# A change to a kernel

A Trainium2 kernel in raw Bass. Each change is traced through the code before it is run; then its result is given, and at the end why.

## The inputs

From the reference program:

~~~python
kernel_name = 'mk_adaln_attn_ffn_d1_seqx_r8_9083c5'
~~~

The reference program's inputs, by name, type and shape:

~~~text
x: float32 [64, 32, 128]
cond_1024: float32 [64, 128]
mask_Bx1x1xS_ff0: float32 [64, 1, 1, 32]
L0_cond_c_attn_w: float32 [128, 384]
L0_cond_c_attn_b: float32 [384]
L0_cond_c_proj_w: float32 [128, 128]
L0_cond_c_proj_b: float32 [128]
L0_cond_uk_w: float32 [128, 128]
L0_cond_uk_b: float32 [128]
L0_cond_uv_w: float32 [128, 128]
L0_cond_uv_b: float32 [128]
L0_attn_q_proj_w: float32 [128, 128]
L0_attn_k_proj_w: float32 [128, 128]
L0_attn_v_proj_w: float32 [128, 128]
L0_attn_b_proj_w: float32 [4, 128]
L0_attn_q_conv_w: float32 [128, 4]
L0_attn_k_conv_w: float32 [128, 4]
L0_attn_v_conv_w: float32 [128, 4]
L0_attn_fir_short_w: float32 [4, 32, 7]
L0_attn_fir_long_w: float32 [4, 32, 31]
L0_attn_alpha: float32 [4, 1]
L0_attn_gmix_w1: float32 [256, 128]
L0_attn_gmix_b1: float32 [256]
L0_attn_gmix_w2: float32 [16, 256]
L0_attn_gmix_b2: float32 [16]
L0_attn_o_norm_w: float32 [32]
L0_attn_o_proj_w: float32 [128, 128]
L0_cond2_WQ_w: float32 [128, 1024]
L0_cond2_WQ_b: float32 [1024]
L0_cond2_WK_w: float32 [128, 1024]
L0_cond2_WK_b: float32 [1024]
L0_cond2_WV_w: float32 [128, 1024]
L0_cond2_WV_b: float32 [1024]
L0_cond2_WO_w: float32 [1024, 128]
L0_cond2_WO_b: float32 [128]
L0_ffn_router_w: float32 [8, 128]
L0_ffn_router_b: float32 [8]
L0_ffn_fc1_w: float32 [8, 512, 128]
L0_ffn_fc1_b: float32 [8, 512]
L0_ffn_fc2_w: float32 [8, 128, 512]
L0_ffn_fc2_b: float32 [8, 128]
L0_ffn_layer_scale: float32 [8, 128]
~~~

## The kernel

This version passes the check below. Parts that the changes do not touch are left out, as marked.

~~~python
import numpy as np
import concourse.bass as bass
from concourse import mybir
from contextlib import ExitStack
NB, L, D = 64, 32, 128
N = NB * L
P = 128
T = N // P
J = P // L
CH = 4
NC = N // CH
H1, D1 = 16, 8
# ... lines 13 to 22 left out
TH, NH = T // 2, N // 2
# ... lines 24 to 47 left out
def program(nc, xT, w, cst, mask, fc1, fc2, xscr, yscr, nscr, vscr, uscr, zscr, out):
# ... lines 49 to 53 left out
    with ctx:
# ... lines 55 to 198 left out
        for half in range(2):
            USES += [(half, n, c) for n in "vkq" for c in range(2)] + [(half, n, 0) for n in ("vt0", "vt1", "beta", "nk", "nq")]
            USES += [(half, "gn", h) for h in range(H2)] + [(half, "ga", h) for h in range(H2)]
# ... lines 202 to 216 left out
        def _(sp):
# ... lines 218 to 261 left out
            for e in range(E + 1):
                if e < E:
                    if e >= 2:
                        sp.wait_ge(d_xt, e - 1)
                    for s, (a, b) in enumerate(RPARTS):
                        sp.dma_start(XG[0:b - a, e % 2, s, :], xscr[e * CAP + a:e * CAP + b, :]).then_inc(d_xg[e % 2], 16)
                if e >= 1:
                    sp.wait_ge(d_yts, e)
                    for s, (a, b) in enumerate(RPARTS):
# ... lines 271 to 276 left out
        def _(pool):
# ... lines 278 to 286 left out
                               cs("hm16").rearrange("p (o h) -> p o h", o=1).broadcast_to([P, NB, H1]), ALU.mult).then_inc(s_vie, 1)
            pool.wait_ge(s_am, 16 * J)
            pool.tensor_tensor(Mk[:, :, :], Mk[:, :, :], cs("nonc").rearrange("p (o k) -> p o k", o=1).broadcast_to([P, T, K1]), ALU.add).then_inc(s_mk, 1)
            hm4 = cs("hm4").rearrange("p (o h u) -> p o h u", o=1, u=1).broadcast_to([P, G1, 4, K1])
            def expand(t):
                if t % 4 == 0:
                    pool.wait_ge(s_k00, 16 * (t // 4 + 1))
                    pool.wait_ge(s_ksw, 16 * (t // 4 + 1))
                if t >= 2:
                    pool.wait_ge(a_s, t - 1)
                pool.tensor_tensor(Kx[:, t % 2], K0[:, :, t % TH, :].rearrange("p g (o k) -> p g o k", o=1).broadcast_to([P, G1, 4, K1]),
                                   hm4, ALU.mult).then_inc(a_kx, 1)
            def repeat(t):
                pool.wait_ge(s_x[t // 4], 16)
                if t >= 1:
                    pool.wait_ge(a_v, t)
                pool.tensor_copy(Xr, XT[:, t * P:(t + 1) * P].rearrange("p (j o n) -> p j o n", j=J, o=1).broadcast_to([P, J, 4, L])).then_inc(a_xr, 1)
            def shift(t):
                pool.wait_ge(a_mx, t + 1)
                pool.tensor_tensor(S2[:, t % 2], S2[:, t % 2], mx1[:, t % 2].rearrange("p (h o) -> p h o", o=1).broadcast_to([P, H1, K1]),
                                   ALU.subtract).then_inc(a_s3, 1)
            def values(t):
                pool.wait_ge(a_vt, t + 1)
                if t >= 2:
# ... lines 311 to 323 stand in the diff
                    if i > 1:
                        pool.wait_ge(b_qa, 3 * half + i - 1)
                    pool.tensor_tensor(qkv3[0], qkv3[0], prod[i % 2], ALU.add).then_inc(b_qa, 1)
            def v_scaled(half):
                pool.wait_ge(b_coef, half + 1)
                for c in range(2):
                    await_freed(pool, half, f"vt{c}")
                if half:
                    pool.wait_ge(b_solved, 1)
                pool.tensor_tensor(VB, BR[:, :, 2].rearrange("p t h c -> p h t c"),
                                   cf1.rearrange("p h (t o) -> p h t o", o=1).broadcast_to([P, H2, TH, D2]), ALU.mult).then_inc(b_vb, 1)
            def couplings(half):
                for h in range(H2):
                    await_freed(pool, half, "gn", h)
                    pool.tensor_tensor(GN[:, h], GN[:, h], cf2[:, h].rearrange("p (t o) -> p t o", o=1).broadcast_to([P, TH, 64]), ALU.mult).then_inc(b_gsc, 1)
            def short_sum(half, a, b):
                for lag in range(a, b):
                    pool.wait_ge(b_fm, 7 * half + lag + 1)
                    if lag > 1:
                        pool.wait_ge(b_fa, 6 * half + lag - 1)
                    pool.tensor_tensor(fs[:, :, lag:L], fs[:, :, lag:L], prod[lag % 2][:, :, 0:L - lag], ALU.add).then_inc(b_fa, 1)
            def deviations(half):
                pool.wait_ge(b_st, half + 1)
                for t in range(TH):
                    pool.tensor_tensor(DV[:, t].rearrange("p r (h c) -> p (r h) c", h=H2), BR[:, t, 0:3].rearrange("p r h c -> p (r h) c"),
                                       mu[:, t, 0:3].rearrange("p r (h o) -> p (r h) o", o=1).broadcast_to([P, 12, D2]), ALU.subtract).then_inc(b_dev, 1)
            def mix(half):
                pool.wait_ge(b_wts, half + 1)
                for g in range(2):
                    v = BR[:, 4 * g:4 * g + 4, 0:1]
                    pool.tensor_tensor(v.rearrange("p t r h c -> p t (r h) c"), v.rearrange("p t r h c -> p t (r h) c"),
                                       gate[:, 4 * g:4 * g + 4, 0:1].rearrange("p t r (h o) -> p t (r h) o", o=1).broadcast_to([P, 4, H2, D2]), ALU.mult).then_inc(b_mixp, 1)
            def zero3():
                pool.wait_ge(a_h, T)
                pool.wait_ge(a_s, T)
                pool.memset(kx3, 0.0).then_inc(c_zero, 1)
                pool.memset(Zt, 0.0).then_inc(d_zt, 1)
            def shift3(t):
                pool.wait_ge(c_mx, t + 1)
                pool.tensor_tensor(Sc, Sc, mx3.rearrange("p (h o) -> p h o", o=1).broadcast_to([P, H3, K3]), ALU.subtract).then_inc(c_s3, 1)
            def diag3(t):
                pool.wait_ge(c_ptc, t + 1)
                if t >= 1:
# ... lines 367 to 391 stand in the diff
            pool.wait_ge(d_slot, 1)
            pool.wait_ge(d_xz, 16 * 6)
            pool.wait_ge(c_ytm, T)
            for s in range(2):
                for t in range(T):
                    pool.indirect_dma_start(out=xscr, out_offset=bass.IndirectOffsetOnAxis(ap=sI[:, s * T + t:s * T + t + 1], axis=0),
                                            in_=Y[:, t, :], in_offset=None).then_inc(d_sc, 16)
            for r in range(2):
                pool.wait_ge(d_yd[r], 16 * 3 * E // 2)
            pool.wait_ge(d_yz, 16)
            for t in range(T):
                for s in range(2):
                    pool.indirect_dma_start(out=YG[:, s, t, :], out_offset=None, in_=yscr,
                                            in_offset=bass.IndirectOffsetOnAxis(ap=gI[:, s * T + t:s * T + t + 1], axis=0)).then_inc(d_ga[t // 4], 16)
        @block.tensor
        def _(pe):
            mm = pe.matmul
            def q_proj(n):
                pe.wait_ge(s_x[n], 16)
                mm(bank(n if n < 2 else 6), wt("wqkv", 0, D), XT[:, n * NC:(n + 1) * NC], start=True, stop=True).then_inc(s_qp, 1)
            def k_proj(n):
                mm(bank(2 + n if n < 2 else 7), wt("wqkv", D, 2 * D), XT[:, n * NC:(n + 1) * NC], start=True, stop=True).then_inc(s_kp, 1)
            pe.wait_ge(s_w, 16)
            mm(bank(4, NB), wt("ukT"), wt("condT"), start=True, stop=True)
# ... lines 416 to 426 left out
            def image_values():
                pe.wait_ge(s_wb, 16)
                pe.wait_ge(s_z1, 4)
                for i, name in enumerate(("wk3", "wv3")):
# ... lines 431 to 460 left out
                for j in range(J):
                    ins = mm(PS[:, 3, j * P:(j + 1) * P], Xr[:, j].rearrange("p o n -> p (o n)"),
                             wt("wqkv", 2 * D, 3 * D), start=True, stop=True)
                ins.then_inc(a_v, 1)
            def turn(t):
                pe.wait_ge(a_pn, t + 1)
                pe.wait_ge(a_pie, t + 1)
                if t >= 1:
                    pe.wait_ge(a_pt, 2 * t)
                    pe.wait_ge(a_hs, t)
                for g in range(G1):
                    pe.transpose(PS[:, 2, g * P:(g + 1) * P], Pn1[:, g * P:(g + 1) * P], ident)
                pe.transpose(PS[0:64, 4, 0:P], Pie1[:, t % 2].rearrange("p j h -> p (j h)"), ident).then_inc(a_t, 1)
            def weigh(t):
                pe.wait_ge(a_pt, 2 * t + 2)
                pe.wait_ge(a_vx, t + 1)
                if t >= 1:
                    pe.wait_ge(a_at, t)
                for j in range(J):
                    for g in range(G1):
                        ins = mm(PS[32 * g:32 * g + 32, 5, 32 * j:32 * j + 32], Vx1[:, t % 2, j, 32 * g:32 * g + 32],
                                 PT1[:, t % 2, g, 32 * j:32 * j + 32], start=True, stop=True)
                ins.then_inc(a_pv, 1)
            def project(t):
# ... lines 485 to 491 stand in the diff
                        if n == 2:
                            pe.wait_ge(s_z2s, 2)
                        else:
                            pe.wait_ge(s_qsw, 48)
                            pe.wait_ge(s_ksw, 48)
                        q_proj(n)
# ... lines 498 to 503 stand in the diff
                if 1 <= t <= T:
                    turn(t - 1)
            def take(half, name, n=0):
                b, _, free, count = use(half, name, n)
                if count > 1:
                    pe.wait_ge(free, count - 1)
                return b
            def filled(ins, half, name, n=0):
                ins.then_inc(use(half, name, n)[1], 1)
            def proj(half):
                if half == 0:
                    pe.wait_ge(s_qsw, 64)
                    pe.wait_ge(s_ksw, 64)
                for i, name in ((2, "v"), (1, "k"), (0, "q")):
                    for c in range(2):
                        n = 2 * half + c
                        pe.wait_ge(a_hs, 4 * n + 4)
                        b = take(half, name, c)
                        filled(mm(bank(b), wt(name + "pT"), hT[:, n * NC:(n + 1) * NC], start=True, stop=True), half, name, c)
            def v_turn(half):
                pe.wait_ge(b_silu, 3 * half + 1)
                for c in range(2):
                    b = take(half, f"vt{c}")
                    for i in range(4):
# ... lines 528 to 551 left out
            def couplings(half):
                pe.wait_ge(b_silu, 3 * half + 3)
                gram(half, "gn", qkv[1], qkv[1])
            def readings(half):
                gram(half, "ga", qkv[1], qkv[0])
# ... lines 557 to 620 left out
                        o = 64 * (h % 2)
                        ins = mm(PS[o:o + 64, 4 + f, (h // 2) * 64:(h // 2 + 1) * 64], kt3[64 * f:64 * f + 64, 64 * h:64 * h + 64],
                                 PTd[64 * f:64 * f + 64, h].rearrange("p i q -> p (i q)"), start=True, stop=True)
                ins.then_inc(c_pv, 1)
            def keys3(t):
                pe.wait_ge(c_ks, 2 * t + 2)
                for c in range(C3):
                    ins = pe.transpose(PS[:, c // 4, (c % 4) * P:(c % 4 + 1) * P], kpl[:, c, :], ident)
                ins.then_inc(c_t, 1)
            def scores3(t):
                pe.wait_ge(c_kx, t + 1)
                if t >= 1:
                    pe.wait_ge(c_s1, 2 * t)
                for j in range(J):
                    for c in range(C3):
                        ins = mm(PS[32 * j:32 * j + 32, 2 + c // 4, (c % 4) * 68:(c % 4 + 1) * 68], qs[:, c, 32 * j:32 * j + 32],
                                 kx3[:, c, j].rearrange("p h k -> p (h k)"), start=True, stop=True)
                ins.then_inc(c_s, 1)
            def output3(t):
                pe.wait_ge(c_at, 2 * t + 2)
                mm(bank(4, P), Z2[:, t * P:(t + 1) * P], PiT3, start=True, stop=False)
                for c in range(C3):
                    ins = mm(bank(4, P), wt("wo3", c * P, (c + 1) * P), aT3[:, c, :], start=False, stop=(c == C3 - 1))
                ins.then_inc(c_y, 1)
            def turn3(t):
# ... lines 646 to 652 stand in the diff
                    if t >= 1:
                        pe.wait_ge(c_ts, 2 * t)
                    proj3(t, "wq3", c_q)
                    proj3(t, "wk3", c_k)
                if t >= 1:
                    image3(t - 1)
                    weigh3(t - 1)
# ... lines 660 to 665 stand in the diff
            image_values()
            for t in range(TH):
# ... lines 668 to 686 stand in the diff
            pe.wait_ge(d_oh, 1)
            ohf = OH[:, :, :, :].rearrange("p s t e -> p (s t e)")
            mm(bank(1, 2 * T * E), cs("before"), ohf, start=True, stop=True)
            mm(bank(2, 2 * T * E), cs("ones"), ohf, start=True, stop=True).then_inc(d_cum, 1)
            for c in range(CH):
                if c >= 1:
                    pe.wait_ge(d_x1s, c)
                for i in range(4):
                    t = 4 * c + i
                    ins = pe.transpose(bank(7, P, i * P), XT[:, t * P:(t + 1) * P], ident)
                ins.then_inc(d_x1t, 1)
            pe.wait_ge(d_slot, 1)
            pe.wait_ge(d_fw, 32)
            for e in range(E):
                pe.wait_ge(d_xg[e % 2], 16 * 3 * (e // 2 + 1))
                if e:
                    pe.wait_ge(d_xts, e)
                for s, (a, b) in enumerate(RPARTS):
                    ins = pe.transpose(bank(0, b - a, a), XG[0:b - a, e % 2, s, :], cs("ident")[0:b - a, 0:b - a])
                ins.then_inc(d_xt, 1)
                pe.wait_ge(d_xts, e + 1)
                for m in range(HC):
                    if e:
                        pe.wait_ge(d_f1s, HC * (e - 1) + m + 1)
                    mm(bank(1 + m, CAP), FW[:, e, 0, m * P:(m + 1) * P], XGT[:, e % 2], start=True, stop=True).then_inc(d_f1, 1)
# ... lines 712 to 720 left out
                for s, (a, b) in enumerate(RPARTS):
# ... lines 722 to 724 left out
        def _(act):
# ... lines 726 to 732 left out
                kps = bank(2 + n if n < 2 else 7).rearrange("p (t j n) -> p t j n", j=J, n=L)
                if n >= 2:
                    act.wait_ge(a_kx, 4 * (n - 1))
                s = 4 * (n % 2)
                for g in range(G1):
                    for j in range(J):
                        A(K0[32 * j:32 * j + 32, g, s:s + 4, 1:K1], kps[32 * g:32 * g + 32, :, j, :], ACT.Identity,
                          bias=wt("bk1")[32 * g:32 * g + 32]).then_inc(s_ksw, 1)
            def softexp(t):
                act.wait_ge(a_s3, t + 1)
                if t >= 2:
                    act.wait_ge(a_pie, t - 1)
                A(P1[:, t % 2].rearrange("p h k -> p (h k)"), S2[:, t % 2].rearrange("p h k -> p (h k)"), ACT.Exp).then_inc(a_p, 1)
            def turned(t):
                act.wait_ge(a_t, t + 1)
                if t >= 2:
                    act.wait_ge(a_pv, t - 1)
                A(PT1[:, t % 2].rearrange("p g n -> p (g n)"), bank(2), ACT.Copy).then_inc(a_pt, 1)
                if t >= 2:
                    act.wait_ge(a_h, t - 1)
                A(PiT1[0:64, t % 2], PS[0:64, 4, 0:P], ACT.Copy).then_inc(a_pt, 1)
            def weighed(t):
                act.wait_ge(a_pv, t + 1)
                A(aT1[:, t % 2], bank(5, P), ACT.Copy).then_inc(a_at, 1)
# ... lines 757 to 765 stand in the diff
                if 1 <= t <= T:
                    turned(t - 1)
                if t in (5, 8):
                    k_swizzle(2 if t == 5 else 3)
            def out_of_bank(dst, src, *u, func=ACT.Copy, **kw):
                freed(A(dst, src, func, **kw), *u)
            def inputs(half):
                act.wait_ge(b_pad, half + 1)
                for i, name in ((2, "v"), (1, "k"), (0, "q")):
                    for c in range(2):
                        b = await_full(act, half, name, c)
                        out_of_bank(pre[i][:, 16 * c:16 * c + 16, 3:PADW], bank(b).rearrange("p (b l) -> p b l", l=L), half, name, c)
            def v_rows_out(half):
                act.wait_ge(b_cv, 2 * half + 1)
                A(qkv[2], qkv[2], ACT.Silu).then_inc(b_silu, 1)
                act.wait_ge(b_cv, 2 * half + 2)
                A(qkv[1], qkv[1], ACT.Silu).then_inc(b_silu, 1)
                for c in range(2):
                    await_freed(act, half, "q", c)
                for i in range(4):
                    if i >= 3:
                        act.wait_ge(b_qa, 3 * half + i - 2)
                    A(prod[i % 2] if i else qkv3[0], pre[0][:, :, i:i + L], ACT.Copy, scale=wt("cwq", i, i + 1)).then_inc(b_qm, 1)
                for c in range(2):
# ... lines 790 to 802 left out
            def short_taps(half, a, b):
                for lag in range(a, b):
                    if lag >= 3:
                        act.wait_ge(b_fa, 6 * half + lag - 2)
                    if lag:
                        A(prod[lag % 2][:, :, 0:L - lag], qkv3[2][:, :, 0:L - lag], ACT.Copy, scale=wt("firs", 6 - lag, 7 - lag)).then_inc(b_fm, 1)
                    else:
                        A(fs, qkv3[2], ACT.Copy, scale=wt("firs", 6, 7)).then_inc(b_fm, 1)
            def gelus(half):
# ... lines 812 to 817 left out
            def rows_out(half):
# ... lines 819 to 822 left out
            def variances(half):
# ... lines 824 to 826 left out
            def delta_variance(half):
                for g in range(2):
                    act.wait_ge(b_dd, 2 * half + g + 1)
                    A(DD[:, 4 * g:4 * g + 4], DD[:, 4 * g:4 * g + 4], ACT.Square).then_inc(b_ddsq, 1)
                act.wait_ge(b_std, half + 1)
                A(sd, sd, ACT.Sqrt, scale=1.0 / (D2 - 1)).then_inc(b_stds, 1)
            def gate_exp(half):
                act.wait_ge(b_ee, half + 1)
                A(gate, gate, ACT.Exp).then_inc(b_exp, 1)
            def finish(half):
                act.wait_ge(b_mix, half + 1)
                A(OS, O, ACT.Square).then_inc(b_osq, 1)
                act.wait_ge(b_ors, 2 * half + 1)
                A(oms, oms, ACT.Sqrt).then_inc(b_ors, 1)
                for c in range(2):
                    b = await_full(act, half, "ot", c)
                    freed(A(OT[:, c * NC:(c + 1) * NC], bank(b), ACT.Copy, scale=wt("onw")), half, "ot", c)
            def project3s(t, dst, bias, ready, done):
                for c in range(C3):
                    if c % 4 == 0:
                        act.wait_ge(ready, 2 * t + 1 + c // 4)
                    ins = A(dst[:, c, :], PS[:, c // 4, (c % 4) * P:(c % 4 + 1) * P], ACT.Identity, bias=wt(bias, c, c + 1))
                    if c % 4 == 3:
                        ins.then_inc(done, 1)
            def softexp3(t):
                act.wait_ge(c_s3, t + 1)
                if t >= 1:
                    act.wait_ge(c_pie, t)
                A(P3.rearrange("p h k -> p (h k)"), Sc.rearrange("p h k -> p (h k)"), ACT.Exp).then_inc(c_p, 1)
            def image3s(t):
                act.wait_ge(c_pit, t + 1)
                A(PiT3, PS[0:64, 4, 0:P], ACT.Copy).then_inc(c_pits, 1)
            def keys3s(t):
                act.wait_ge(c_t, t + 1)
                for i in range(2):
                    A(kt3[:, 512 * i:512 * i + 512], bank(i), ACT.Copy).then_inc(c_ts, 1)
            def weighed3(t):
                act.wait_ge(c_pv, t + 1)
                for f in range(2):
                    A(aT3[:, :, 64 * f:64 * f + 64], bank(4 + f).rearrange("p (c n) -> p c n", c=C3), ACT.Copy).then_inc(c_at, 1)
            def out3(t):
                act.wait_ge(c_y, t + 1)
# ... lines 869 to 875 stand in the diff
                    project3s(t, qs, "bq3", c_q, c_qs)
                if t >= 1:
                    image3s(t - 1)
                if t < T:
                    if t >= 1:
                        act.wait_ge(c_kx, t)
                    project3s(t, kpl, "bk3", c_k, c_ks)
                if t >= 1:
# ... lines 884 to 889 stand in the diff
                    softexp3(t)
            for n in range(2):
                k_swizzle(n)
            for i in range(4):
                act.wait_ge(s_z1p, i + 1)
                A(Z1[:, 4 * i:4 * i + 4, :].rearrange("p t c -> p (t c)"), PS[0:64, 6 + i % 2, :], ACT.Copy).then_inc(s_z1, 1)
            act.wait_ge(s_wb, 16)
            act.wait_ge(s_ak, 1)
            for c in range(C3):
                A(ak3[:, c * NB:(c + 1) * NB], bank(6, NB, NB * c), ACT.Identity, bias=wt("bk3", c, c + 1))
            for c in range(C3):
                ins = A(av3[:, c * NB:(c + 1) * NB], bank(7, NB, NB * c), ACT.Identity, bias=wt("bv3", c, c + 1))
            ins.then_inc(s_ak3, 2)
            for t in range(TH):
                tile1(t)
                if t in (1, 3):
                    r = t // 2
                    act.wait_ge(s_z2p, r + 1)
# ... lines 908 to 931 stand in the diff
            A(LG, LG, ACT.Exp).then_inc(d_exps, 1)
            for e in range(E):
                for m in range(HC):
                    act.wait_ge(d_f1, HC * e + m + 1)
                    A(GH[:, e % 2, m], bank(1 + m, CAP), ACT.Gelu, bias=wt("fb1", e * HC + m, e * HC + m + 1)).then_inc(d_f1s, 1)
        @block.vector
        def _(dve):
            chain = [0]
            def link(ins):
                chain[0] += 1
                ins.then_inc(ch_v, 1)
                dve.wait_ge(ch_v, chain[0])
            def q_swizzle(n):
                dve.wait_ge(s_qp, n + 1)
                qps = bank(n if n < 2 else 6).rearrange("p (t j n) -> p t j n", j=J, n=L)
                s = n % 2
                if n >= 2:
                    dve.wait_ge(a_s, 4 * (n - 1))
                for g in range(G1):
                    for j in range(J):
                        dve.tensor_scalar(Qd[32 * j:32 * j + 32, g].rearrange("p (s t j n) -> p s t j n", s=2, j=J, n=L)[:, s, :, j, :],
                                          qps[32 * g:32 * g + 32, :, j, :], wt("bq1")[32 * g:32 * g + 32], None, ALU.add).then_inc(s_qsw, 1)
                dve.wait_ge(s_imgsb, 2)
                if n >= 2:
# ... lines 956 to 960 left out
            def mask1(t):
                dve.wait_ge(a_s, t + 1)
                for i in range(2):
                    dve.scalar_tensor_tensor(out=S2[:, t % 2, 8 * i:8 * i + 8, :], in0=PS[:, i, 0:264].rearrange("p (h k) -> p h k", h=8),
                                             scalar=float(1.0 / np.sqrt(np.float32(D1))),
                                             in1=cs("c01").rearrange("p (o k) -> p o k", o=1).broadcast_to([P, 8, K1]),
                                             op0=ALU.mult, op1=ALU.mult).then_inc(a_s1, 1)
                dve.wait_ge(a_s1, 2 * t + 2)
                link(dve.tensor_tensor(S2[:, t % 2], S2[:, t % 2], Mk[:, t:t + 1, :].broadcast_to([P, H1, K1]), ALU.add))
                dve.tensor_reduce(mx1[:, t % 2], S2[:, t % 2], AX.X, ALU.max).then_inc(a_mx, 1)
            def values1(t):
                dve.wait_ge(a_v, t + 1)
                if t >= 1:
                    dve.wait_ge(a_vx, t)
                dve.tensor_tensor(Vt1, PS[:, 3, :].rearrange("p (j c) -> p j c", j=J),
                                  wt("bv1r").rearrange("p (o c) -> p o c", o=1).broadcast_to([P, J, P]), ALU.add).then_inc(a_vt, 1)
            def norm1(t):
                dve.wait_ge(a_p, t + 1)
                link(dve.tensor_reduce(sm1, P1[:, t % 2], AX.X, ALU.add))
                link(dve.reciprocal(rs1, sm1))
                if t >= 1:
                    dve.wait_ge(a_t, t)
                dve.tensor_tensor(Pn1.rearrange("p (h k) -> p h k", h=H1), P1[:, t % 2, :, 1:K1],
                                  rs1.rearrange("p (h o) -> p h o", o=1).broadcast_to([P, H1, L]), ALU.mult).then_inc(a_pn, 1)
# ... lines 985 to 1003 stand in the diff
                y = qkv3[i]
                link(dve.tensor_scalar(y, pre[i][:, :, 0:L], wt("cw" + name, 0, 1), None, ALU.mult))
                for k in range(1, 4):
                    ins = dve.scalar_tensor_tensor(out=y, in0=pre[i][:, :, k:k + L], scalar=wt("cw" + name, k, k + 1), in1=y, op0=ALU.mult, op1=ALU.add)
                    if k < 3:
                        link(ins)
                ins.then_inc(b_cv, 1)
            def zero_pads(half):
                dve.memset(br(0, 3360).rearrange("p (b l) -> p b l", l=PADW)[:, :, 0:3], 0.0).then_inc(b_pad, 1)
            def coefficients(half):
                for name in ("beta", "nk", "nq"):
                    await_freed(dve, half, name)
                dve.reciprocal(nq, nq)
                link(dve.reciprocal(nk, nk))
                link(dve.tensor_tensor(cf1, beta, nk, ALU.mult))
                dve.tensor_tensor(cf2, cf1, nk, ALU.mult).then_inc(b_coef, 1)
            def couple(half, name, lag=None):
                G, m = (GN, "maskn") if name == "gn" else (GA, "maska")
                for h in range(H2):
                    b = await_full(dve, half, name, h)
                    freed(dve.tensor_tensor(G[:, h], bank(b).rearrange("p (t n) -> p t n", n=64),
                                            cs(m).rearrange("p (o n) -> p o n", o=1).broadcast_to([P, TH, 64]), ALU.mult), half, name, h)
                    if lag:
                        long_filter(half, lag + 2 * h, lag + 2 * h + 2)
            def long_filter(half, a, b):
                v = qkv3[2]
                if a == 0:
                    dve.wait_ge(b_silu, 3 * half + 1)
                    link(dve.tensor_scalar(fl, v, wt("firl", 30, 31), None, ALU.mult))
                for lag in range(max(a, 1), b):
                    ins = dve.scalar_tensor_tensor(out=fl[:, :, lag:L], in0=v[:, :, 0:L - lag], scalar=wt("firl", 30 - lag, 31 - lag),
                                                   in1=fl[:, :, lag:L], op0=ALU.mult, op1=ALU.add)
                    if lag < 30:
                        link(ins)
                    else:
                        ins.then_inc(b_fl, 1)
            def gate_in(half):
# ... lines 1041 to 1043 left out
            def solve(half, a, b):
                if a == 0:
                    dve.wait_ge(b_u0, 16 * J * (half + 1))
                    dve.wait_ge(b_pn, 16 * J * (half + 1))
                for j in range(a, b):
                    m = L - 1 - j
                    link(dve.tensor_tensor(tmpU[:, 0:m, :], PN[:, j + 1:L, j:j + 1].broadcast_to([P, m, D2]),
                                           U[:, j:j + 1, :].broadcast_to([P, m, D2]), ALU.mult))
                    ins = dve.tensor_tensor(U[:, j + 1:L, :], U[:, j + 1:L, :], tmpU[:, 0:m, :], ALU.add)
                    if j < L - 2:
                        link(ins)
                    else:
                        ins.then_inc(b_solved, 1)
            def stats(half):
# ... lines 1058 to 1066 left out
            def spreads(half):
# ... lines 1068 to 1071 left out
            def delta_stats(half):
# ... lines 1073 to 1142 left out
                ins.then_inc(c_kx, 1)
            def mask3(t):
                dve.wait_ge(c_s, t + 1)
                if t >= 1:
                    dve.wait_ge(c_p, t)
                for i in range(2):
                    dve.scalar_tensor_tensor(out=Sc[:, 8 * i:8 * i + 8, :], in0=PS[:, 2 + i, 0:272].rearrange("p (h k) -> p h k", h=8), scalar=1.0 / 8.0,
                                             in1=cs("band").rearrange("p (o k) -> p o k", o=1).broadcast_to([P, 8, K3]), op0=ALU.mult, op1=ALU.add).then_inc(c_s1, 1)
                dve.wait_ge(c_s1, 2 * t + 2)
                dve.tensor_reduce(mx3, Sc, AX.X, ALU.max).then_inc(c_mx, 1)
            def norm3(t):
                dve.wait_ge(c_p, t + 1)
                link(dve.tensor_reduce(sm3, P3, AX.X, ALU.add))
                link(dve.reciprocal(rs3, sm3))
                dve.tensor_tensor(Pn3.rearrange("p (h k) -> p h k", h=H3), P3[:, :, 1:L + 1],
                                  rs3.rearrange("p (h o) -> p h o", o=1).broadcast_to([P, H3, L]), ALU.mult).then_inc(c_pn, 1)
                link(dve.tensor_tensor(sm3, P3[:, :, 0], rs3, ALU.mult))
                if t >= 1:
                    dve.wait_ge(c_pit, t)
                dve.tensor_tensor(Pie3, sm3.rearrange("p (o h) -> p o h", o=1).broadcast_to([P, J, H3]),
                                  cs("jm4").rearrange("p (j o) -> p j o", o=1).broadcast_to([P, J, H3]), ALU.mult).then_inc(c_pie, 1)
                dve.wait_ge(c_pn, t + 1)
                if t >= 1:
                    dve.wait_ge(c_ptd, t)
                dve.transpose(PTc, Pn3).then_inc(c_ptc, 1)
# ... lines 1168 to 1182 stand in the diff
                    norm3(t)
            dve.wait_ge(s_w, 16)
            dve.wait_ge(s_zero, 1)
            for n in range(2):
                q_swizzle(n)
            dve.wait_ge(s_c, 16)
            dve.wait_ge(s_mk, 2)
            for t in range(TH):
                tile1(t)
            dve.wait_ge(s_wb, 16)
# ... lines 1193 to 1218 stand in the diff
                tile3(t)
            dve.wait_ge(c_lg, T)
            eb = lambda x: x.rearrange("p (t o) -> p t o", o=1).broadcast_to([P, T, E])
            rk = cs("rank").rearrange("p (o e) -> p o e", o=1).broadcast_to([P, T, E])
            link(dve.tensor_reduce(lm, LG, AX.X, ALU.max))
            dve.tensor_tensor(LG, LG, eb(lm), ALU.subtract).then_inc(d_ex, 1)
            dve.wait_ge(d_exps, 1)
            link(dve.tensor_reduce(lm, LG, AX.X, ALU.add))
            link(dve.reciprocal(lm, lm))
            link(dve.tensor_tensor(LG, LG, eb(lm), ALU.mult))
            for s in range(2):
                link(dve.tensor_reduce(tv[:, s], LG, AX.X, ALU.max))
                link(dve.tensor_tensor(tq, LG, eb(tv[:, s]), ALU.is_equal))
                link(dve.tensor_tensor(tq, tq, rk, ALU.mult))
                link(dve.tensor_reduce(tk[:, s], tq, AX.X, ALU.max))
                link(dve.tensor_tensor(OH[:, s], rk, eb(tk[:, s]), ALU.is_equal))
                if s == 0:
                    link(dve.scalar_tensor_tensor(out=LG, in0=OH[:, 0], scalar=-4.0, in1=LG, op0=ALU.mult, op1=ALU.add))
            link(dve.tensor_tensor(lm, tv[:, 0], tv[:, 1], ALU.add))
            link(dve.tensor_scalar(lm, lm, EPS, None, ALU.add))
            link(dve.reciprocal(lm, lm))
            link(dve.tensor_tensor(tv, tv, lm.rearrange("p (o t) -> p o t", o=1).broadcast_to([P, 2, T]), ALU.mult))
            link(dve.tensor_scalar(vl, tv, EPS, None, ALU.is_gt))
            dve.tensor_tensor(OH, OH, vl.rearrange("p s (t o) -> p s t o", o=1).broadcast_to([P, 2, T, E]), ALU.mult).then_inc(d_oh, 1)
            dve.wait_ge(d_cum, 1)
# ... lines 1244 to 1269 left out
            for e in range(E):
# ... lines 1271 to 1281 left out
                for s, (a, b) in enumerate(RPARTS):
# ... lines 1283 to 1360 left out
~~~

## The check

Each version is built for the chip and then run in the instruction-level simulator with its race detector on. The run must end, and the outputs must be finite and agree with the reference within bounds. A version can fail by a data race, a semaphore race, a deadlock, NaN or inf, wrong values, a read of memory that it has not written, or a refusal by the build. The simulator fills memory that was never written with NaN and refuses most reads of bytes that still belong to an earlier tile.

## Change 1, to the kernel above

~~~diff
--- before.py
+++ after.py
@@ -311,13 +311,15 @@
                     pool.wait_ge(a_pv, t - 1)
                 pool.tensor_tensor(Vx1[:, t % 2], Vt1, cs("hmv").rearrange("p (o c) -> p o c", o=1).broadcast_to([P, J, P]),
                                    ALU.mult).then_inc(a_vx, 1)
-            def tile1(t):
+            def tile1(t, pieces=()):
                 if t < T:
                     expand(t)
                     repeat(t)
                 if 1 <= t <= T:
+                    shift(t - 1)
                     values(t - 1)
-                    shift(t - 1)
+                for piece in pieces:
+                    piece(0)
             def q_sum(half):
                 for i in range(1, 4):
                     pool.wait_ge(b_qm, 4 * half + i + 1)
@@ -367,25 +369,25 @@
                     pool.wait_ge(c_pv, t)
                 pool.tensor_tensor(PTd, PTc.rearrange("p (h o q) -> p h o q", h=H3, o=1).broadcast_to([P, H3, 2, L]),
                                    cs("jm2").rearrange("p (o i u) -> p o i u", o=1, u=1).broadcast_to([P, H3, 2, L]), ALU.mult).then_inc(c_ptd, 1)
-            def tile3(t):
+            def tile3(t, pieces=()):
                 if t >= 1:
                     diag3(t - 1)
                 if t < T:
                     shift3(t)
-            for t in range(TH + 1):
+                for piece in pieces:
+                    piece(1)
+            for t in range(TH + 2):
                 tile1(t)
             PIECES = ((), (q_sum,), (lambda h: short_sum(h, 1, 3),), (v_scaled, couplings, lambda h: short_sum(h, 3, 5)),
-                      (lambda h: short_sum(h, 5, 7),), (), (deviations,), ())
-            for i, pieces in enumerate(PIECES):
-                tile1(TH + 1 + i)
-                for piece in pieces:
-                    piece(0)
+                      (lambda h: short_sum(h, 5, 7),), (), (), (deviations,))
+            for piece in PIECES[0]:
+                piece(0)
+            for i in range(1, TH):
+                tile1(TH + 1 + i, PIECES[i])
             mix(0)
             zero3()
-            for i, pieces in enumerate(PIECES):
-                tile3(i)
-                for piece in pieces:
-                    piece(1)
+            for t in range(TH):
+                tile3(t, PIECES[t])
             mix(1)
             for t in range(TH, T + 1):
                 tile3(t)
@@ -485,7 +487,7 @@
                 pe.wait_ge(a_at, t + 1)
                 mm(PS[:, 4, P:2 * P], Z1[:, t, :], PiT1[0:64, t % 2], start=True, stop=False)
                 mm(PS[:, 4, P:2 * P], wt("cproj"), aT1[:, t % 2], start=False, stop=True).then_inc(a_h, 1)
-            def tile1(t):
+            def tile1(t, pieces=()):
                 if t < T:
                     if t in (5, 8):
                         n = 2 if t == 5 else 3
@@ -498,6 +500,8 @@
                         k_proj(n)
                     scores(t)
                     v_rows(t)
+                for piece in pieces:
+                    piece(0)
                 if t >= 2:
                     weigh(t - 2)
                     project(t - 2)
@@ -646,7 +650,7 @@
                 pe.wait_ge(c_ys, t + 1)
                 pe.transpose(bank(5, P), YT, ident)
                 mm(bank(5, E, P), YT, wt("rwT"), start=True, stop=True).then_inc(c_yt, 1)
-            def tile3(t):
+            def tile3(t, pieces=()):
                 if t < T:
                     if t % (T // CH) == 0:
                         await_freed(pe, t // TH, "op", t // 4 % 2)
@@ -660,6 +664,8 @@
                 if t < T:
                     keys3(t)
                     scores3(t)
+                for piece in pieces:
+                    piece(1)
                 if t >= 1:
                     output3(t - 1)
                     turn3(t - 1)
@@ -668,19 +674,18 @@
                 tile1(t)
                 if t in (1, 3):
                     image_output(t // 2)
-            tile1(TH)
             PIECES = ((proj,), (v_turn,), (norms,), (couplings,), (readings,), (gates, filters_turn), (), (read_out,))
-            for i, pieces in enumerate(PIECES):
-                tile1(TH + 1 + i)
-                for piece in pieces:
-                    piece(0)
+            for t in range(TH, TH + 2):
+                tile1(t)
+            for piece in PIECES[0]:
+                piece(0)
+            for i in range(1, TH):
+                tile1(TH + 1 + i, PIECES[i])
             tile1(T + 1)
             out_proj(0)
             pe.wait_ge(s_z2, 16)
-            for i, pieces in enumerate(PIECES):
-                tile3(i)
-                for piece in pieces:
-                    piece(1)
+            for t in range(TH):
+                tile3(t, PIECES[t])
             out_proj(1)
             for t in range(TH, T + 1):
                 tile3(t)
@@ -757,9 +762,11 @@
             def projected(t):
                 act.wait_ge(a_h, t + 1)
                 A(hT[:, t * P:(t + 1) * P], bank(4, P, P), ACT.Identity, bias=wt("cpb")).then_inc(a_hs, 1)
-            def tile1(t):
+            def tile1(t, pieces=()):
                 if 1 <= t <= T:
                     softexp(t - 1)
+                for piece in pieces:
+                    piece(0)
                 if t >= 2:
                     weighed(t - 2)
                     projected(t - 2)
@@ -869,7 +876,7 @@
                 A(YT, bank(4, P), ACT.Identity, bias=wt("bo3")).then_inc(c_ys, 1)
                 act.wait_ge(c_yt, t + 1)
                 A(Y[:, t, :], bank(5, P), ACT.Copy).then_inc(c_ytm, 1)
-            def tile3(t):
+            def tile3(t, pieces=()):
                 if t < T:
                     if t == 0:
                         act.wait_ge(c_zero, 1)
@@ -884,6 +891,8 @@
                     weighed3(t - 1)
                 if t < T:
                     keys3s(t)
+                for piece in pieces:
+                    piece(1)
                 if t >= 1:
                     out3(t - 1)
                 if t < T:
@@ -908,24 +917,21 @@
                     for o in range(2):
                         ins = A(Z2s[:, 8 * r + o:8 * r + 8:2, :], PS[0:64, 6 + o, :].rearrange("p (h c) -> p h c", c=P), ACT.Copy)
                     ins.then_inc(s_z2s, 1)
-            tile1(TH)
             PIECES = ((inputs,), (v_rows_out,), (squares, lambda h: short_taps(h, 0, 3)), (lambda h: short_taps(h, 3, 5),),
-                      (lambda h: short_taps(h, 5, 7),), (gelus, rows_out), (variances,), ())
-            for i, pieces in enumerate(PIECES):
-                tile1(TH + 1 + i)
-                for piece in pieces:
-                    piece(0)
+                      (lambda h: short_taps(h, 5, 7),), (gelus, rows_out), (), (variances,))
+            for t in range(TH, TH + 2):
+                tile1(t)
+            for piece in PIECES[0]:
+                piece(0)
+            for i in range(1, TH):
+                tile1(TH + 1 + i, PIECES[i])
             tile1(T + 1)
-            delta_variance(0)
-            gate_exp(0)
-            finish(0)
-            for i, pieces in enumerate(PIECES):
-                tile3(i)
-                for piece in pieces:
-                    piece(1)
-            delta_variance(1)
-            gate_exp(1)
-            finish(1)
+            for rest in (delta_variance, gate_exp, finish):
+                rest(0)
+            for t in range(TH):
+                tile3(t, PIECES[t])
+            for rest in (delta_variance, gate_exp, finish):
+                rest(1)
             for t in range(TH, T + 1):
                 tile3(t)
             act.wait_ge(d_ex, 1)
@@ -985,19 +991,19 @@
                 link(dve.tensor_tensor(sm1, P1[:, t % 2, :, 0], rs1, ALU.mult))
                 dve.tensor_tensor(Pie1[:, t % 2], sm1.rearrange("p (o h) -> p o h", o=1).broadcast_to([P, J, H1]),
                                   cs("jm4").rearrange("p (j o) -> p j o", o=1).broadcast_to([P, J, H1]), ALU.mult).then_inc(a_pie, 1)
-            def tile1(t, fill_a=None, fill_b=None):
+            def tile1(t, pieces=(), fill=None):
                 if t < T:
                     mask1(t)
-                if fill_a:
-                    fill_a(0)
+                if fill:
+                    fill(0)
                 if t < T:
                     values1(t)
                 if t in (5, 8):
                     q_swizzle(2 if t == 5 else 3)
+                for piece in pieces:
+                    piece(0)
                 if 1 <= t <= T:
                     norm1(t - 1)
-                if fill_b:
-                    fill_b(0)
             def convolve(half, i, name):
                 for c in range(2):
                     await_freed(dve, half, name, c)
@@ -1168,15 +1174,15 @@
             def logits3(t):
                 dve.wait_ge(c_ytm, t + 1)
                 dve.tensor_tensor(LG[:, t], bank(5, E, P), wt("rbr"), ALU.add).then_inc(c_lg, 1)
-            def tile3(t, fill_a=None, fill_b=None):
+            def tile3(t, pieces=(), fill=None):
                 if t < T:
                     keys3(t)
-                if fill_a:
-                    fill_a(1)
+                if fill:
+                    fill(1)
                 if t < T:
                     mask3(t)
-                if fill_b:
-                    fill_b(1)
+                for piece in pieces:
+                    piece(1)
                 if t >= 1:
                     logits3(t - 1)
                 if t < T:
@@ -1193,26 +1199,23 @@
             dve.wait_ge(s_z2d, 16)
             dve.wait_ge(s_z1, 4)
             zero_pads(0)
-            tile1(TH)
-            PIECES = {3: (lambda h: couple(h, "gn", 20),), 4: (lambda h: couple(h, "ga"),), 6: (stats, gate_in), 7: (spreads, delta_stats)}
-            FILLS = ((lambda h: convolve(h, 2, "v"), lambda h: convolve(h, 1, "k")),
-                     (lambda h: long_filter(h, 0, 6), lambda h: long_filter(h, 6, 11)),
-                     (lambda h: long_filter(h, 11, 17), lambda h: (long_filter(h, 17, 20), coefficients(h))),
-                     (lambda h: long_filter(h, 28, 31), None),
-                     (lambda h: solve(h, 0, 3), lambda h: solve(h, 3, 6)),
-                     (lambda h: solve(h, 6, 10), lambda h: solve(h, 10, 15)),
-                     (lambda h: solve(h, 15, 21), lambda h: solve(h, 21, L - 1)))
-            for i in range(TH):
-                tile1(TH + 1 + i, *(FILLS[i - 1] if i else ()))
-                for piece in PIECES.get(i, ()):
-                    piece(0)
+            for t in range(TH, TH + 2):
+                tile1(t)
+            PIECES = {3: (coefficients, lambda h: couple(h, "gn", 20),), 4: (lambda h: couple(h, "ga"),), 7: (stats, gate_in, delta_stats, spreads)}
+            BETWEEN = (lambda h: convolve(h, 2, "v"), lambda h: long_filter(h, 0, 5), lambda h: long_filter(h, 10, 15),
+                       lambda h: long_filter(h, 28, 31), lambda h: solve(h, 0, 3), lambda h: solve(h, 6, 10), lambda h: solve(h, 15, 21), lambda h: None)
+            INSIDE = (None, lambda h: convolve(h, 1, "k"), lambda h: long_filter(h, 5, 10), lambda h: long_filter(h, 15, 20), None,
+                      lambda h: solve(h, 3, 6), lambda h: solve(h, 10, 15), lambda h: solve(h, 21, L - 1))
+            BETWEEN[0](0)
+            for i in range(1, TH):
+                tile1(TH + 1 + i, PIECES.get(i, ()), INSIDE[i])
+                BETWEEN[i](0)
             for rest in (mixture, mixed, normalise, residual):
                 rest(0)
             zero_pads(1)
-            for i in range(TH):
-                tile3(i, *(FILLS[i - 1] if i else ()))
-                for piece in PIECES.get(i, ()):
-                    piece(1)
+            for t in range(TH):
+                tile3(t, PIECES.get(t, ()), INSIDE[t])
+                BETWEEN[t](1)
             for rest in (mixture, mixed, normalise, residual):
                 rest(1)
             for t in range(TH, T + 1):
~~~

### Trace

1. Hunks in order.
- Pool `tile1`: `shift(t - 1)` now precedes `values(t - 1)`, and pieces run last inside the tile (S2, Vx1, a_mx, a_vt).
- Pool `tile3` and loops: pieces move inside; `deviations` moves from index 6 to 7.
- PE `tile1`: pieces run after `v_rows(t)` and before `weigh(t - 2)`. PE `tile3`: pieces run after `scores3(t)` and before `output3`.
- PE loops: tiles 8 and 9, piece 0, then tiles 10 to 16 with pieces 1 to 7.
- ACT `tile1`: pieces run after `softexp`. ACT `tile3`: after `keys3s`. `variances` moves from 6 to 7.
- DVE `tile1`: order is mask1, fill, values1, q_swizzle, pieces, norm1. DVE `tile3`: keys3, fill, mask3, pieces, logits3, norm3.
- DVE loops: FILLS become INSIDE and BETWEEN; `coefficients` joins piece 3; `stats, gate_in` move to 7, and `delta_stats` precedes `spreads`.

2. Tile counts. N = 2048, T = 16, TH = 8. Every engine runs tiles 8 and 9, then `tile1(TH + 1 + i, ...)` for i = 1..7, which is tiles 10 to 16. PE and ACT then run `tile1(T + 1)` = 17. Pool's `range(TH + 2)` covers 0 to 9. The tile sequence has no gap or repeat. In half 1, tiles 0 to 7 carry pieces and 8 to 16 follow.

3. Are the filter and solve ranges complete and in order? Long filter: BETWEEN[1] 0–5, INSIDE[2] 5–10, BETWEEN[2] 10–15, INSIDE[3] 15–20, `couple(h, "gn", 20)` 20–28 over four heads, BETWEEN[3] 28–31. The last trip, lag 30, increments b_fl. Solve: 0–3, 3–6, 6–10, 10–15, 15–21, 21–31, ending in b_solved. All links stay on DVE, so each read follows a waited write.

4. Pool's swap. `shift(9)` waits `a_mx, 10` from mask1(9); `values(9)` waits `a_vt, 10` from values1(9). Both are in DVE tile 9, with mask1 first, so the new order matches the producer. S2 and Vx1 keep their own waits.

5. Tile 10, i = 1. DVE has done `convolve(h, 2, "v")` in BETWEEN[0], so b_cv = 1. ACT runs softexp(9), then `v_rows_out`, which waits b_cv 1 and 2. The second comes from INSIDE[1], reached after mask1(10), which needs only PE scores(10). PE's `v_turn` waits `b_silu, 1`, supplied by ACT. ACT's tap 3 waits `b_qa, 1`, from Pool `q_sum`, which follows shift(9) and values(9), whose producers are in DVE tile 9. DVE norm1(9) waits a_p 10, issued ahead of ACT's pieces. No cycle appears.

6. Tile 11. ACT `short_taps(0, 3)` needs no Pool wait; Pool `short_sum(1, 3)` waits b_fm 2 and 3 from it. `squares` and `norms` are left out, but each sits where the tile waits ahead of it have been met: PE's scores(11) and v_rows(11) need mask1(10) and values1(10), both done. norm1(10) needs a_t 10, from turn(9) in PE tile 10.

7. Tile 12. DVE runs mask1(12), lags 15–20, values1(12), then `coefficients`, then `couple`. PE issues scores and v_rows before `couplings`, so values1 cannot be held by the gram. If gram reuses one of its own banks, its `pe.wait_ge(free, count - 1)` is met by DVE's couple, which needs no later PE work. Pool `v_scaled` waits `b_coef, 1` and `couplings` waits each gn freed; DVE supplies both before norm1(11). ACT lags 3 and 4 wait b_fa 1 and 2, from Pool tile 11.

8. Tiles 13 to 15. couple ga pairs with PE `readings`. BETWEEN[4] `solve(h, 0, 3)` waits b_u0 and b_pn, fed by DMAs of VB and GN, whose Pool writers ran in tile 12. The DMA queue's code is left out; nothing printed makes those transfers wait for tile 14. Pool `short_sum(5, 7)` and ACT `short_taps(5, 7)` keep the same interlock. Gates and filters_turn pair with ACT gelus and rows_out in tile 14 on both engines.

9. Tile 16 is the tight one, since pieces now precede norm1(15). DVE finishes solve, then stats, gate_in, delta_stats, spreads. Could stats need read_out? No: the old order ran stats before the final solve piece, so it depends on neither. Pool's deviations waits b_st, after shift(15) and values(15), whose producers are mask1(15) and values1(15). ACT's variances follows softexp(15) and serves spreads. PE `read_out` precedes weigh(14), so delta_stats can get its rows.

10. Could delta_stats itself wait for ACT's `b_ddsq`? ACT issues that in `delta_variance(0)`, after turned(15) in tile 16, which needs a_t 16, hence a_pn 16 from norm1(15), now behind delta_stats. Such a wait would close a cycle. The body of delta_stats is left out. What is printed shows ACT waiting for b_dd and b_std, and spreads as a separate function; whether b_ddsq is awaited in delta_stats or in mixture cannot be seen. The matching hazards, b_std raised before spreads fills sd, or DD sharing bytes with DV, rest on the same unseen lines. No printed line creates either.

11. Half 1. In tile 1 DVE does keys3, convolve k, mask3; PE runs v_turn after scores3(1); ACT runs v_rows_out after keys3s(1); Pool runs q_sum after shift3(1), which waits c_mx 2 from mask3(1). All are reached without the pieces. In tile 0, ACT's inputs waits b_pad 2, issued by `zero_pads(1)` before tile 0 on DVE. In tile 7, spreads waits ACT variances, which waits Pool deviations after shift3(7), fed by mask3(7) ahead of the pieces. PE output3(6), ACT out3(6) and DVE logits3(6) come after the pieces in matching order.

12. PSUM and operands. No new operand shapes or engines appear; only order moves. Tile banks 0 to 5 keep their semaphores, and the piece banks go through `take`, `await_full` and `await_freed`, which count uses rather than positions. The q and k projections for t = 8 precede proj, which waits `s_qsw, 64` and `s_ksw, 64`.

13. Weighing. Every printed wait finds a producer that is not behind it. The riskiest placement is delta_stats ahead of norm1(15) in tile 16; on the printed lines it is closed by PE running its pieces before `weigh(t - 2)`, so read_out does not need norm1(15). The remaining doubt is an unseen wait on b_ddsq, which would deadlock. The forecast is a pass.

Verdict before the run: it passes the check (chance of passing: 66 in 100).

### Result

The version passed the check.

## Why change 1 passed

A near version deadlocked:

~~~text
DeadlockException: Deadlock detected!
simulate(): machine quiescent with 43 timeline(s) still parked — deadlock:
  core 0 I-1431: parked on SemWait { wait: SyncWait { sync_type: semaphore, id: 149, ant_name: Some("b_free1"), wait_mode: sem_ge_imm, wait_value: Some(6), wait_reg: None }, receive_overhead_ns: 29 }
  core 0 I-373: parked on SemWait { wait: SyncWait { sync_type: semaphore, id: 156, ant_name: Some("b_coef"), wait_mode: sem_ge_imm, wait_value: Some(1), wait_reg: None }, receive_overhead_ns: 8 }
[cut]
~~~

From that version to this one:

~~~diff
--- before.py
+++ after.py
@@ -318,8 +318,7 @@
                 if 1 <= t <= T:
                     shift(t - 1)
+                    values(t - 1)
                 for piece in pieces:
                     piece(0)
-                if 1 <= t <= T:
-                    values(t - 1)
             def q_sum(half):
                 for i in range(1, 4):
~~~

The placement that the near version got wrong is Pool's `values(t - 1)` relative to its pieces. In tile 12 the Pool piece `v_scaled` waits for `b_coef` 1. DVE raises it in `coefficients`, among its own tile 12 pieces, after `values1(12)`. That call waits for `a_vx` 12 before overwriting `Vt1`, and the twelfth `a_vx` increment comes from Pool's `values(11)`, in Pool's tile 12.

Here `values(t - 1)` precedes `for piece in pieces:`. `values(11)` needs `a_vt` 12, given by `values1(11)` in DVE tile 11, and `a_pv` 10, given by `weigh(9)` in PE tile 11. Neither needs `v_scaled`, so the circle stays open.

The near version ran the pieces first. `v_scaled` then waited for `b_coef`, DVE for `a_vx`, and `values(11)` stood behind `v_scaled` on Pool. I-373 parked on `b_coef` at 1 fits that wait. I-1431, parked on `b_free1` at 6, is likely PE waiting for a bank that DVE had not freed; the cut message does not name the pair.

The rule comes from the code: an engine's wait must not need an increment placed behind it on the same queue. Before the change, the pieces ran after `tile1` returned, with `values` already issued.

On a chip. No chip run of this version is shown, and a pass in the simulator leaves that open.

The trace in hindsight. The forecast was right. Steps 4 and 7 came nearest: step 4 checked only `a_vt` for `values(9)`, and step 7 cleared `values1` of the gram and had `v_scaled` supplied by DVE. Neither followed `values1(12)` to `a_vx` 12 and `values(11)`, the edge that `values` ahead of the pieces satisfies. Step 13 named `delta_stats` as the riskiest placement; the near run points to Pool's `values`.

Steps 6, 8, 9 and 10 rested partly on left-out bodies. The pass settles step 10's doubts in the simulator: no deadlock through `b_ddsq`, and no reported race over `sd` or DD.

To carry over. When filler work moves inside a software-pipelined tile, list each wait in the filler and follow its producer's earlier waits on that engine; any increment they need from the filler's own engine must be issued before that wait.
